# A change to a kernel

A Trainium2 kernel in raw Bass. Each change is traced through the code before it is run; then its result is given, and at the end why.

## The inputs

From the reference program:

~~~python
kernel_name = 'mk_macaron_d2_jaxref_r8_26ffb4'
~~~

The reference program's inputs, by name, type and shape:

~~~text
L0_attn_hidden_states: float32 [16, 256, 128]
L0_attn_attention_mask: int32 [4, 512]
L0_attn_Wq: float32 [128, 128]
L0_attn_bq: float32 [128]
L0_attn_Wqa: float32 [128, 128]
L0_attn_bqa: float32 [128]
L0_attn_Wk: float32 [128, 128]
L0_attn_bk: float32 [128]
L0_attn_Wka: float32 [128, 128]
L0_attn_bka: float32 [128]
L0_attn_Wv: float32 [128, 128]
L0_attn_bv: float32 [128]
L0_attn_gamma: float32 [128]
L0_attn_beta: float32 [128]
L0_ffn_gate_w: float32 [16, 128]
L0_ffn_w_gate_up: float32 [16, 128, 128]
L0_ffn_w_down: float32 [16, 64, 128]
L0_ffn_shared_w_gate: float32 [352, 128]
L0_ffn_shared_w_up: float32 [352, 128]
L0_ffn_shared_w_down: float32 [128, 352]
L0_ffn_shared_gate_w: float32 [1, 128]
L1_attn_Wq: float32 [128, 128]
L1_attn_bq: float32 [128]
L1_attn_Wk: float32 [128, 128]
L1_attn_bk: float32 [128]
L1_ffn_Wr1: float32 [64, 128]
L1_ffn_br1: float32 [64]
L1_ffn_Wr2: float32 [8, 64]
L1_ffn_br2: float32 [8]
L1_ffn_W1: float32 [8, 512, 128]
L1_ffn_b1: float32 [8, 512]
L1_ffn_W2: float32 [8, 128, 512]
L1_ffn_b2: float32 [8, 128]
~~~

## The kernel

This version passes the check below. Parts that the changes do not touch are left out, as marked.

~~~python
import math
from contextlib import ExitStack
import concourse.bass as bass
from concourse import mybir
ALU = mybir.AluOpType
ACT = mybir.ActivationFunctionType
F32 = mybir.dt.float32
F32R = mybir.dt.float32r
U32 = mybir.dt.uint32
AX_X = mybir.AxisListType.X
P = 128
D = 128
TILES = 4
GTOK = TILES * P
SEQ = 256
GROUPS = 8
E0, F0 = 16, 64
PAIRS = E0 // 2
# ... lines 19 to 21 left out
E1, H1 = 8, 512
CH1 = H1 // P
N1 = E1 * CH1
RING = 4
ALL = GROUPS * TILES
SLOTS = GTOK
TOKENS = GROUPS * GTOK
# ... lines 29 to 40 stand in the diff
BIG = 1.0e30
INV = float(D) ** -0.5
# ... lines 43 to 45 left out
W0_COLS = C_SD + len(SH_ROWS) * D
W0_PARTS = 4
# ... lines 48 to 58 stand in the diff
SMALL_COLS = 0
# ... lines 60 to 68 stand in the diff
    with ExitStack() as ctx:
        def sb(name, shape, dt=F32):
            return ctx.enter_context(nc.sbuf_tensor(name, shape, dt))
# ... lines 72 to 78 stand in the diff
                pass
            return high, sb(name + "_low", [P, cols], F32R), raw
        with nc.sbuf_tensor("staged", [P, STAGES, REC], F32R) as staged:
            pass
        w0h, w0l, w0raw = split_weights("w0", W0_COLS)
        with nc.sbuf_tensor("experts_raw", [P, E1, REC], F32) as experts_raw:
            pass
        experts = sb("experts", [P, E1, REC], F32R)
        work = sb("work", [P, 2, RING, GTOK])
        with nc.sbuf_tensor("attn", [P, 2, RING, GTOK], F32) as attn:
# ... lines 89 to 91 left out
        with nc.sbuf_tensor("ysb", [P, 2, BLOCKS, D], F32) as ysb:
            pass
        with nc.sbuf_tensor("sel_raw", [64, PAIRS + 2, P], F32) as sel_raw:
            pass
        sel = sb("sel", [64, PAIRS + 2, P], F32R)
        xn = sb("xn", [P, 2, TILES, D])
        xT = sb("xT", [P, 2, GTOK])
        xh, xl = sb("xh", [P, 2, GTOK], F32R), sb("xl", [P, 2, GTOK], F32R)
# ... lines 100 to 106 stand in the diff
        yT = sb("yT", [P, GTOK])
        hr = sb("hr", [65, GTOK])
        st = sb("st", [P, 2, TILES, 6])
        mv = sb("mv", [P, 2, TILES, 2])
# ... lines 111 to 117 stand in the diff
        hold = sb("hold", [P, 2])
        rt = sb("rt", [P, 8, TILES * (E0 + 1)])
        mx = sb("mx", [P, 8, TILES])
# ... lines 121 to 151 stand in the diff
        YB = [bank[3], bank[4]]
        Y0, CB, TB, RB = bank[4], bank[5], bank[6], bank[6]
# ... lines 154 to 162 stand in the diff
        s_raw1, s_raw2 = sem("s_w1_loaded"), sem("s_w2_loaded")
        s_w12h, s_w12l = sem("s_w12_high"), sem("s_w12_low")
        s_wh, s_wl = sem("s_weights_high"), sem("s_weights_low")
        s_mhalf, s_sel, s_hr1 = sem("s_minus_half"), sem("s_selectors"), sem("s_hr_ones")
        s_bhi, s_blo = sem("s_bias_rows_high"), sem("s_bias_rows_low")
        s_out = sem("s_out")
        s_ve, s_rstd, s_xn = sem("s_var_eps"), sem("s_rstd"), sem("s_xn")
        s_T, s_xh, s_xl = sem("s_xn_transposed"), sem("s_xT_high"), sem("s_xT_low")
        s_ct = sem("s_comb_transposed_copied")
        s_yT, s_xo = sem("s_yT"), sem("s_x_updated_by_ffn")
        s_oT = sem("s_out_transposed")
        r0 = {n: sem("s0_" + n) for n in ("chain", "logits", "d", "exp", "comb", "combT")}
# ... lines 175 to 189 stand in the diff
        m_up, m_he, m_hiA, m_hiD, m_lo, m_Y = (sem("m_" + n) for n in ("up", "gelu_f", "high_act", "high_dve", "low", "down"))
        m_ye, m_yT, m_yo = (sem("m_" + n) for n in ("y_biased", "y_transposed", "y_rows"))
        m_yb = [sem(f"m_y_loaded{p}") for p in (0, 1)]
        A0N = ("ln", "ln_of_1", "one", "two", "ve1", "rstd1", "ve2", "rstd2", "xn", "T", "hT", "q", "k", "qt", "v", "qT", "kT", "l1",
               "d1", "vc", "e1", "wq", "pool", "mixed", "l2", "mixt", "d2", "e2", "w2", "pk")
        a0 = {n: sem("a0_" + n) for n in A0N}
        A1N = ("ln", "ln_of_1", "one", "two", "ve1", "rstd1", "xn", "xnc", "T", "xT", "q", "k", "qT", "kT", "s", "nmax", "e", "a",
               "aT", "aTc", "o")
        a1 = {n: sem("a1_" + n) for n in A1N}
        block = ctx.enter_context(nc.Block())
        def tile_of(g, j):
            return X[:, bass.ds(g * TILES + j, 1), :]
        def group_of(g):
# ... lines 203 to 208 stand in the diff
            if k < PAIRS:
                return w[:, C_D + k * D:C_D + (k + 1) * D]
# ... lines 211 to 219 left out
        def rows(k):
            return P if k < PAIRS else SH_ROWS[k - PAIRS]
        class Chain:
            def __init__(self, eng, s, base, n=0):
                self.eng, self.s, self.base, self.n = eng, s, base, n
            def mark(self, ins):
                self.n += 1
                ins.then_inc(self.s, 1)
            def need(self):
                self.eng.wait_ge(self.s, self.base + self.n)
        def ffn_groups(eng, f, kind, occ, back, finish, then=None, to=None):
# ... lines 231 to 255 left out
        def _(sp):
            sp.dma_start(X[:, 0:TILES, :], x_dram[:, 0:TILES, :]).then_inc(s_x0, 16)
            sp.dma_start(small[:, 0:FIRST_SMALL], small_in[:, 0:FIRST_SMALL]).then_inc(s_small, 16)
            for n in range(W0_PARTS):
                part = slice(n * W0_PART, (n + 1) * W0_PART)
                sp.dma_start(w0raw[:, part], w0_in[:, part]).then_inc(s_raw[n], 16)
# ... lines 262 to 289 stand in the diff
                sp.dma_start(staged[:, t % STAGES, :].bitcast(F32), experts[:, bass.ds(e, 1), :].bitcast(F32))\
                    .then_inc(m_w[t % STAGES], 16)
            def load_y(u, g):
                q = GROUPS * u + g
                if g == 0:
                    for p in (0, 1):
                        done = (MOE_TILES * (u + 1) + 1 - p) // 2
# ... lines 297 to 311 stand in the diff
                    load_y(u, g)
                    if u and g >= 2:
# ... lines 314 to 316 left out
            sp.wait_ge(s_out, 16 * GROUPS)
        @block.gpsimd
        def _(pool):
# ... lines 320 to 323 left out
            def power(s_in, s_done, n, p):
                pool.wait_ge(s_in, n + 1)
                nc.gpsimd.tensor_tensor(rstd[:, p, :], ve[:, p, :], mhalf[:], ALU.pow).then_inc(s_done, 1)
# ... lines 327 to 350 left out
            def step0(n, p, second, norm):
                if norm and second:
                    power(a0["ve2"], a0["rstd2"], n + 1, 1 - p)
                for k in (0, 1):
                    pool.wait_ge(s_w12h, n * 2 + k + 1)
                    high, low = slice(2 * k * H1, (2 * k + 1) * H1), slice((2 * k + 1) * H1, (2 * k + 2) * H1)
                    one = bass.ds(n, 1)
                    nc.gpsimd.tensor_tensor(experts[:, one, low], experts_raw[:, one, low], experts[:, one, high].bitcast(F32),
                                            ALU.subtract).then_inc(s_w12l, 1)
                if norm:
                    if isinstance(n, int) and n == GROUPS - 2:
                        power(s_ve, s_rstd, GROUPS, 0)
                    else:
                        power(a0["ve1"], a0["rstd1"], n + 2, p)
            def step1(n, p, second, norm):
                if norm and second:
# ... lines 367 to 411 stand in the diff
            ffn_groups(pool, 1, 0, 1, ffn0, none)
# ... lines 413 to 418 left out
        def _(act):
            A = nc.scalar.activation
            def w0_high(n):
                part = slice(n * W0_PART, (n + 1) * W0_PART)
                act.wait_ge(s_raw[n], 16)
                A(w0h[:, part], w0raw[:, part], ACT.Copy).then_inc(s_wh, 1)
# ... lines 425 to 474 left out
            def route_rows(u):
                for g in range(GROUPS):
                    q, p = GROUPS * u + g, g % 2
                    act.wait_ge(m_T, q + 1)
                    A(xT[:, p, :], TB[:], ACT.Copy).then_inc(m_xT, 1)
                    act.wait_ge(m_hid, q + 1)
                    if q:
                        act.wait_ge(m_lg, q)
                    A(hr[0:64, :], bank[7][0:64, :], ACT.Gelu, bias=cst("br1", 64)).then_inc(m_ge, 1)
                act.wait_ge(m_below, u + 1)
                A(expd[:], below[:], ACT.Exp).then_inc(m_exp, 1)
            def moe(u):
                route_rows(u)
                def high_x(i):
                    t = MOE_TILES * u + i
                    act.wait_ge(m_gT, t + 1)
                    A(xh[:, t % 2, :], TB[:], ACT.Copy).then_inc(m_xh, 1)
# ... lines 492 to 517 left out
            def attn0():
# ... lines 519 to 525 left out
                def step(n, p, second, norm):
# ... lines 527 to 532 left out
                    for k in (0, 1):
                        high, low = slice(2 * k * H1, (2 * k + 1) * H1), slice((2 * k + 1) * H1, (2 * k + 2) * H1)
# ... lines 535 to 551 left out
            def attn1():
# ... lines 553 to 556 left out
                def step(n, p, second, norm):
# ... lines 558 to 565 left out
                    act.wait_ge(a1["xn"], n + 1)
                    if not (isinstance(n, int) and n < 2):
                        act.wait_ge(a1["o"], n - 1)
                    A(t4(comb_bc[:, p, :]), xn[:, p], ACT.Copy).then_inc(a1["xnc"], 1)
# ... lines 570 to 576 left out
                        ahead1(n + 1, 1 - p)
# ... lines 578 to 585 stand in the diff
            ffn_groups(act, 1, 0, 1, back0, finish0)
# ... lines 587 to 590 left out
        def _(pe):
# ... lines 592 to 596 left out
            def transpose4(dst, src, n=P):
                for j in range(TILES):
                    last = nc.tensor.transpose(dst[0:n, j * P:(j + 1) * P], src(j), ident)
                return last
# ... lines 601 to 689 left out
            def start_a0(n, p):
                pe.wait_ge(a0["hT"], n + 1)
                MM(bank[p][:], cst("wq"), xT[:, p, :], start=True, stop=True).then_inc(a0["q"], 1)
            def keys(n, p):
                MM(bank[2 + p][:], cst("wk"), xT[:, p, :], start=True, stop=True).then_inc(a0["k"], 1)
            def start_a1(n, p):
                pe.wait_ge(a1["xT"], n + 1)
                MM(bank[2 + p][:], cst("wk1"), xT[:, p, :], start=True, stop=True).then_inc(a1["k"], 1)
                if not (isinstance(n, int) and n < 2):
                    pe.wait_ge(a1["two"], n - 1)
                MM(bank[p][:], cst("wq1"), xT[:, p, :], start=True, stop=True).then_inc(a1["q"], 1)
# ... lines 701 to 707 stand in the diff
                    pe.wait_ge(a0["hT"], 1)
                out_T(s_yT, r + 1)
            def route_rows(u):
                def front(g):
                    q, p = GROUPS * u + g, g % 2
# ... lines 713 to 719 stand in the diff
                    pe.wait_ge(m_xT, q + 1)
                    if q:
                        pe.wait_ge(m_ge, q)
                    MM(bank[7][0:64, :], cst("wr1"), xT[:, p, :], start=True, stop=True).then_inc(m_hid, 1)
# ... lines 724 to 733 left out
                    if q:
                        pe.wait_ge(m_pos, q)
# ... lines 736 to 745 left out
            def moe(u):
                pe.wait_ge(s_ones, 1)
# ... lines 748 to 757 stand in the diff
                    n = t * CH1 + c
# ... lines 759 to 798 left out
            def tok_major(dst, src, w, bias=None):
                if bias is not None:
                    row = brow[:, bias, :].unsqueeze(1).broadcast_to([64, TILES, D])
# ... lines 802 to 806 left out
            def attn0():
                tri0, tri1 = cst("tri0"), cst("tri1")
# ... lines 809 to 867 left out
            def attn1():
                def weights_T(n, p):
                    pe.wait_ge(a1["a"], n + 1)
                    for j in range(TILES):
                        for h in (0, 1):
                            at = (j % 2) * SEQ + h * P
# ... lines 874 to 914 left out
            pe.wait_ge(s_hr1, 1)
# ... lines 916 to 922 left out
        def _(dve):
            V = nc.vector
# ... lines 925 to 930 stand in the diff
                V.tensor_tensor(w0l[:, part], w0raw[:, part], w0h[:, part].bitcast(F32), ALU.subtract).then_inc(s_wl, 1)
# ... lines 932 to 934 left out
            def variance(ch, src, p):
# ... lines 936 to 943 left out
                ch.mark(last)
                yield
# ... lines 946 to 954 stand in the diff
                yield from variance(ch, lambda j: tile_of(g, j), p)
                plus_eps(p).then_inc(s_ve, 1)
            def norm_of(m, g, p):
                dve.wait_ge(s_rstd, m + 1)
                normed(lambda j: tile_of(g, j), p).then_inc(s_xn, 1)
            def split(m, p):
                dve.wait_ge(s_xh, m + 1)
                V.tensor_tensor(xl[:, p, :], TB[:], xh[:, p, :].bitcast(F32), ALU.subtract).then_inc(s_xl, 1)
            def tab(i, w):
                return rt[:, i, 0:TILES * w].rearrange("p (j e) -> p j e", j=TILES)
            def route_max(ch, s, r, E, w):
# ... lines 966 to 972 left out
                ins = V.tensor_tensor(tab(0, E), lg[:, :, 0:E], over(rmx[:, 0, :], E), ALU.subtract)
# ... lines 974 to 1046 left out
            def all_of(steps):
                for _ in steps:
                    pass
# ... lines 1050 to 1093 left out
                normed(lambda j: tile_of(n, j), p).then_inc(a1["xn"], 1)
# ... lines 1095 to 1140 left out
            def in_turns(*all_steps):
                left = list(all_steps)
# ... lines 1143 to 1258 left out
            mch = Chain(dve, m_chain, 0)
            def then(ins):
                mch.mark(ins)
                mch.need()
            def route_rows(u):
                def head(g):
                    p = g % 2
                    for j in range(TILES):
                        last = V.bn_stats(st[:, p, j, :], tile_of(g, j))
                    then(last)
                    for j in range(TILES):
                        last = V.bn_aggr(mv[:, p, j, :], st[:, p, j, :])
                    then(last)
# ... lines 1272 to 1282 stand in the diff
                    for j in range(TILES):
                        last = V.max(top[:, g * TILES + j, :], bank[5][:, j * 32:j * 32 + E1])
                    then(last)
# ... lines 1286 to 1291 stand in the diff
                                         top_f[:].unsqueeze(2).broadcast_to([P, 2 * TILES, E1]), ALU.is_equal))
                    ins = V.tensor_tensor(mask[:, p], chosen[:, :, 0, :], chosen[:, :, 1, :], ALU.add)
# ... lines 1294 to 1296 left out
                    V.tensor_tensor(so_far[:, g + 1, :], so_far[:, g, :], in_group[:], ALU.add).then_inc(m_sofar, 1)
                    dve.wait_ge(m_sofar, q + 1)
                def place(g):
                    q = GROUPS * u + g
                    dve.wait_ge(m_rank, q + 1)
# ... lines 1302 to 1334 stand in the diff
                dve.wait_ge(m_exp, u + 1)
                then(V.tensor_reduce(esum[:, 0, :], expd[:], AX_X, ALU.add))
                then(V.reciprocal(esum[:, 1, :], esum[:, 0, :]))
                for k in (0, 1):
                    last = V.scalar_tensor_tensor(share[:, k, :], expd[:, :, k], 0.5, esum[:, 1, :], ALU.mult, ALU.mult)
                then(last)
            def moe(u):
                route_rows(u)
                tile_list(u)
                shares(u)
                def low_x(i):
                    t = MOE_TILES * u + i
                    dve.wait_ge(m_xh, t + 1)
                    V.tensor_tensor(xl[:, t % 2, :], TB[:], xh[:, t % 2, :].bitcast(F32), ALU.subtract).then_inc(m_xl, 1)
                def rows_out(i):
                    t = MOE_TILES * u + i
                    dve.wait_ge(m_yT, t + 1)
# ... lines 1352 to 1359 stand in the diff
                    t = MOE_TILES * u + i
                    n = t * CH1 + c
# ... lines 1362 to 1365 left out
                    else:
# ... lines 1367 to 1396 stand in the diff
            ffn_groups(dve, 1, 0, 1, back0, finish)
# ... lines 1398 to 1401 left out
def kernel(**inputs):
# ... lines 1403 to 1425 left out
    wr2 = np.concatenate([a["L1_ffn_Wr2"].T, a["L1_ffn_br2"][None, :]], axis=0)
    parts = {
# ... lines 1428 to 1441 left out
        "iota": np.broadcast_to(np.tile(np.arange(E1), 2 * TILES), (P, 2 * TILES * E1)),
        "region": np.broadcast_to(np.tile(np.arange(E1) * TOKENS, TILES), (P, TILES * E1)),
# ... lines 1444 to 1449 stand in the diff
    shared_down = np.zeros((len(SH_ROWS) * P, D), np.float32)
    shared_down[:SHARED] = a["L0_ffn_shared_w_down"].T
# ... lines 1452 to 1456 left out
    ], axis=1)
    w1 = a["L1_ffn_W1"].transpose(2, 0, 1).reshape(D, -1)
    w2 = a["L1_ffn_W2"].transpose(0, 2, 1).reshape(E1 * CH1, P, D).transpose(1, 0, 2).reshape(P, -1)
# ... lines 1460 to 1471 stand in the diff
    args.append(nc.dram_tensor("out", arrays["x"].shape, F32, kind="ExternalOutput").ap())
    program(nc, *args)
    r = run(nc, [arrays], core_ids=[0])
    return r.results[0]["out"]
~~~

## The check

Each version is built for the chip and then run in the instruction-level simulator with its race detector on. The run must end, and the outputs must be finite and agree with the reference within bounds. A version can fail by a data race, a semaphore race, a deadlock, NaN or inf, wrong values, a read of memory that it has not written, or a refusal by the build. The simulator fills memory that was never written with NaN and refuses most reads of bytes that still belong to an earlier tile.

## Change 1, to the kernel above

~~~diff
--- before.py
+++ after.py
@@ -29,12 +29,13 @@
 MOE_TILES = (2 * TOKENS + E1 * (SLOTS - 1)) // SLOTS
 BLOCKS = SLOTS // P
 STAGES = 4
-IDX_RING = 8
-XG_RING = 4
+XG_RING = 3
+ROW_RING = 3
+ROW = D + 4
 REC = 4 * H1 + 8
 B1_AT, B2_AT = 4 * H1, 4 * H1 + CH1
-TAB_ROWS = (E1 + 1) * TOKENS
-Y_ROWS = 2 * TOKENS + TAB_ROWS
+SLOT_ROWS = (E1 + 1) * TOKENS
+Y_ROWS = 2 * TOKENS + 2 * SLOTS
 LO = 32
 HI_BY_ACT = (1, 3)
 EPS = 1e-5
@@ -48,11 +49,10 @@
 W0_PART = W0_COLS // W0_PARTS
 SMALL = [
     ("ident", P), ("gate0", E0 + 1), ("tie", TILES * E0),
-    ("wr1", 64), ("wr2", E1), ("br1", 1), ("gamma", 1), ("beta", 1),
-    ("bq", 1), ("bk", 1), ("wq", D), ("wqa", D), ("wk", D), ("wka", D), ("wv", D), ("bqa_row", D),
-    ("bka_row", D), ("bv_row", D), ("wq1", D), ("wk1", D), ("bq1", 1), ("bk1", 1), ("tri0", SEQ),
-    ("tri1", P), ("before", P), ("iota", 2 * TILES * E1), ("region", TILES * E1), ("upto", E1 * E1),
-    ("first_of", MOE_TILES * E1), ("quarter_of", MOE_TILES),
+    ("wr1", 64), ("wr2", E1), ("br1", 1), ("wq1", D), ("wk1", D), ("bq1", 1), ("bk1", 1), ("before", P), ("iota", 2 * TILES * E1), ("region", TILES * E1), ("upto", E1 * E1),
+    ("first_of", MOE_TILES * E1), ("quarter_of", MOE_TILES), ("slot", BLOCKS), ("spare", MOE_TILES * BLOCKS),
+    ("gamma", 1), ("beta", 1), ("bq", 1), ("bk", 1), ("wq", D), ("wqa", D), ("wk", D), ("wka", D), ("wv", D),
+    ("bqa_row", D), ("bka_row", D), ("bv_row", D), ("tri0", SEQ), ("tri1", P),
 ]
 FIRST_SMALL = P + E0 + 1 + TILES * E0
 SMALL_AT = {}
@@ -60,9 +60,9 @@
 for _n, _w in SMALL:
     SMALL_AT[_n] = (SMALL_COLS, _w)
     SMALL_COLS += _w
-def program(nc, x_in, small_in, sel_in, w0_in, w1_in, w2_in, bias_in, ids_in, empty_in, out):
-    tables = [nc.dram_tensor(f"slots{u}", (TAB_ROWS // BLOCKS, 2 * BLOCKS), U32) for u in (0, 1)]
-    normed_rows = nc.dram_tensor("normed_rows", (TOKENS, D), F32)
+ATTN0_AT = SMALL_AT["gamma"][0]
+def program(nc, x_in, small_in, sel_in, w0_in, w1_in, w2_in, bias_in, ids_in, out):
+    slot_rows = nc.dram_tensor("slot_rows", (SLOT_ROWS // BLOCKS, BLOCKS * ROW), F32)
     y_rows = nc.dram_tensor("y_rows", (Y_ROWS, D), F32)
     x_dram = x_in.rearrange("a (b p) d -> p (a b) d", p=P)
     out_dram = out.rearrange("a (b p) d -> p (a b) d", p=P)
@@ -72,7 +72,38 @@
         def sem(name):
             return ctx.enter_context(nc.semaphore(name))
         X = sb("x_sb", [P, GROUPS * TILES, D])
-        small = sb("small_sb", [P, SMALL_COLS])
+        small = sb("small_sb", [P, ATTN0_AT])
+        with ExitStack() as over_attn0:
+            def rsb(name, shape, dt=F32):
+                return over_attn0.enter_context(nc.sbuf_tensor(name, shape, dt))
+            to_row = rsb("to_row", [P, 4, BLOCKS], U32)
+            to_f = rsb("to_f", [P, 2, BLOCKS])
+            dn = rsb("dn", [P, 2, E1])
+            left = rsb("left", [P, 2, MOE_TILES])
+            live = rsb("live", [P, 3, MOE_TILES, BLOCKS])
+            pos = rsb("pos", [P, ROW_RING, TILES, 2], U32)
+            top = rsb("top", [P, ALL, E1])
+            top_at = rsb("top_at", [P, TILES, E1], U32)
+            top_f = rsb("top_f", [P, 2 * TILES])
+            chosen = rsb("chosen", [P, TILES, 2, E1])
+            mask = rsb("mask", [P, 2, TILES, E1])
+            rank = rsb("rank", [P, TILES, E1])
+            at = rsb("at", [P, TILES, 2, E1])
+            pos_f = rsb("pos_f", [P, TILES, 2])
+            in_group = rsb("in_group", [P, E1])
+            below = rsb("below", [P, ALL, E1])
+            expd = rsb("expd", [P, ALL, E1])
+            esum = rsb("esum", [P, 2, ALL])
+            share = rsb("share", [P, 2, ALL])
+            n_int = rsb("n_int", [P, 2, E1], U32)
+            upto_t = rsb("upto_t", [P, E1, E1])
+            cum = rsb("cum", [P, 2, E1])
+            past = rsb("past", [P, MOE_TILES, E1])
+            skip = rsb("skip", [P, MOE_TILES, E1])
+            tile_f = rsb("tile_f", [P, 3, MOE_TILES])
+            tile_u = rsb("tile_u", [P, 2, MOE_TILES], U32)
+        small0 = sb("attn0_sb", [P, SMALL_COLS - ATTN0_AT])
+        brow = sb("brow", [64, 3, D], F32R)
         def split_weights(name, cols):
             high = sb(name + "_high", [P, cols], F32R)
             with nc.sbuf_tensor(name + "_raw", [P, cols], F32) as raw:
@@ -100,7 +131,7 @@
         with nc.sbuf_tensor("ysT", [P, 2, SLOTS], F32) as ysT:
             pass
         combT = sb("combT", [64, 2, GTOK], F32R)
-        with nc.sbuf_tensor("xg", [P, XG_RING, BLOCKS, D], F32) as xg:
+        with nc.sbuf_tensor("xg", [P, XG_RING, BLOCKS, ROW], F32) as xg:
             pass
         comb_bc = sb("comb_bc", [P, 2, GTOK])
         term = sb("term", [P, 2, GTOK])
@@ -111,7 +142,6 @@
         ve = sb("ve", [P, 2, TILES])
         rstd = sb("rstd", [P, 2, TILES])
         mhalf = sb("mhalf", [P, TILES])
-        brow = sb("brow", [64, 3, D], F32R)
         euler = sb("euler", [P, TILES * E1])
         gates = sb("gates", [P, 3, 2 * TILES])
         cm = sb("cm", [P, TILES, P], F32R)
@@ -121,31 +151,11 @@
         rmx = sb("rmx", [P, 8, TILES])
         rsum = sb("rsum", [P, 2, TILES])
         rinv = sb("rinv", [P, 2, TILES])
-        ids = sb("ids", [P, ALL, 2, 2], U32)
-        idx = sb("idx", [P, IDX_RING, 2 * BLOCKS], U32)
-        pos = sb("pos", [P, ALL, 2], U32)
+        ids = sb("ids", [P, ALL], U32)
+        row = sb("row", [P, ROW_RING, TILES, ROW])
+        n_next = sb("n_next", [P, E1 + 1])
         ones = sb("ones", [P, P])
-        top = sb("top", [P, ALL, E1])
-        top_at = sb("top_at", [P, TILES, E1], U32)
-        top_f = sb("top_f", [P, 2 * TILES])
-        chosen = sb("chosen", [P, TILES, 2, E1])
-        mask = sb("mask", [P, 2, TILES, E1])
-        rank = sb("rank", [P, TILES, E1])
-        at = sb("at", [P, TILES, 2, E1])
-        pos_f = sb("pos_f", [P, TILES, 2])
-        in_group = sb("in_group", [P, E1])
         so_far = sb("so_far", [P, GROUPS + 1, E1])
-        below = sb("below", [P, ALL, E1])
-        expd = sb("expd", [P, ALL, E1])
-        esum = sb("esum", [P, 2, ALL])
-        share = sb("share", [P, 2, ALL])
-        n_int = sb("n_int", [P, 2, E1], U32)
-        upto_t = sb("upto_t", [P, E1, E1])
-        cum = sb("cum", [P, 2, E1])
-        past = sb("past", [P, MOE_TILES, E1])
-        skip = sb("skip", [P, MOE_TILES, E1])
-        tile_f = sb("tile_f", [P, 2, MOE_TILES])
-        tile_u = sb("tile_u", [P, 2, MOE_TILES], U32)
         bank = [ctx.enter_context(nc.psum_tensor(f"bank{i}", [P, GTOK], F32)) for i in range(8)]
         GATE, UP = bank[0:2], bank[2:4]
         RINGB = [bank[0], bank[1], bank[2], bank[7]]
@@ -154,9 +164,11 @@
         CB2 = [bank[5], bank[7]]
         def cst(name, rows=P):
             a, w = SMALL_AT[name]
+            if a >= ATTN0_AT:
+                return small0[0:rows, a - ATTN0_AT:a - ATTN0_AT + w]
             return small[0:rows, a:a + w]
         ident = cst("ident")
-        B_ROWS = SMALL_AT["bqa_row"][0]
+        B_ROWS = SMALL_AT["bqa_row"][0] - ATTN0_AT
         s_small, s_small2, s_sel_raw = sem("s_first_small_loaded"), sem("s_small_loaded"), sem("s_sel_loaded")
         s_x0, s_x1 = sem("s_first_x_loaded"), sem("s_x_loaded")
         s_raw = [sem(f"s_w0_raw{n}_loaded") for n in range(W0_PARTS)]
@@ -175,15 +187,13 @@
         s_up, s_silu, s_t, s_u, s_uh, s_ul, s_dn = (sem("s0_" + n) for n in ("up", "silu", "gated", "scaled", "high", "low", "down"))
         s_gate, s_cb = sem("s0_gate"), sem("s0_comb_bc")
         s_ids, s_tail, s_ones = sem("s_ids_loaded"), sem("s_expert_biases_loaded"), sem("s_ones")
-        s_empty = sem("s_tables_empty")
         m_chain, m_x = sem("m_chain"), sem("m_x_updated")
         m_ve, m_rstd, m_xn, m_T, m_xT = (sem("m_" + n) for n in ("var_eps", "rstd", "xn", "transposed", "xT"))
         m_hid, m_ge, m_lg, m_mask, m_rank, m_pos = (sem("m_" + n) for n in ("hidden", "gelu_r", "logits", "mask", "rank", "pos"))
-        m_st = [sem(f"m_xn_stored{p}") for p in (0, 1)]
-        m_tab = [sem(f"m_table{u}_written") for u in (0, 1)]
+        m_rows = [sem(f"m_rows_sent{b}") for b in range(ROW_RING)]
+        m_ids, m_live, m_to = sem("m_row_ids"), sem("m_live_slots"), sem("m_result_rows")
         m_sofar, m_cnt, m_tile, m_below, m_exp = (sem("m_" + n) for n in ("so_far", "counts", "tile_list", "below", "exp"))
         m_w = [sem(f"m_staged{b}") for b in range(STAGES)]
-        m_ix = [sem(f"m_idx{b}") for b in range(IDX_RING)]
         m_xg = [sem(f"m_gathered{b}") for b in range(XG_RING)]
         m_sc = [sem(f"m_scattered{p}") for p in (0, 1)]
         m_gT, m_xh, m_xl = (sem("m_" + n) for n in ("gathered_T", "xg_high", "xg_low"))
@@ -203,6 +213,8 @@
             return X[:, bass.ts(g, TILES), :]
         def t4(ap):
             return ap.rearrange("p (j d) -> p j d", j=TILES)
+        def y_pair(p):
+            return work[:, 1, 2 * p:2 * p + 2, :].rearrange("p a (b k d) -> p (a b) (k d)", k=2, d=D)
         def over(col, n):
             return col.unsqueeze(2).broadcast_to([P, TILES, n])
         def down_w(w, k):
@@ -262,28 +274,26 @@
                 if n == 1:
                     sp.dma_start(sel_raw[:], sel_in).then_inc(s_sel_raw, 16)
             sp.dma_start(X[:, TILES:, :], x_dram[:, TILES:, :]).then_inc(s_x1, 16)
-            sp.dma_start(small[:, FIRST_SMALL:], small_in[:, FIRST_SMALL:]).then_inc(s_small2, 16)
+            sp.dma_start(small[:, FIRST_SMALL:], small_in[:, FIRST_SMALL:ATTN0_AT]).then_inc(s_small2, 16)
+            sp.dma_start(small0[:], small_in[:, ATTN0_AT:]).then_inc(s_small2, 16)
             sp.dma_start(experts_raw[:, :, H1:2 * H1], w1_in.rearrange("p (e c) -> p e c", e=E1)).then_inc(s_raw1, 16)
             sp.dma_start(experts_raw[:, :, 3 * H1:4 * H1], w2_in.rearrange("p (e c) -> p e c", e=E1)).then_inc(s_raw2, 16)
             sp.dma_start(experts[:, :, 4 * H1:].bitcast(F32), bias_in).then_inc(s_tail, 16)
-            sp.dma_start(ids[:].rearrange("p a s c -> p (a s c)"), ids_in).then_inc(s_ids, 16)
-            for table in tables:
-                sp.dma_start(table[:], empty_in).then_inc(s_empty, 16)
-            def store_rows(u, g):
-                q = GROUPS * u + g
-                sp.wait_ge(m_xn, q + 1)
-                rows_of = normed_rows[g * GTOK:(g + 1) * GTOK, :].rearrange("(j p) d -> p j d", p=P)
-                sp.dma_start(rows_of, xn[:, g % 2]).then_inc(m_st[g % 2], 16)
+            sp.dma_start(ids[:], ids_in).then_inc(s_ids, 16)
             def stage(u, i):
                 t = MOE_TILES * u + i
                 if i == 0:
                     sp.wait_ge(m_tile, u + 1)
-                    sp.wait_ge(m_tab[u], 16 * 2 * ALL)
                     sp.wait_ge(s_tail, 16)
-                row = sp.value_load(tile_u[0:1, 0, i:i + 1], min_val=0, max_val=TAB_ROWS // BLOCKS - P)
-                if t >= IDX_RING:
-                    sp.wait_ge(m_sc[t % 2], 16 * BLOCKS * ((t - IDX_RING) // 2 + 1))
-                sp.dma_start(idx[:, t % IDX_RING, :], tables[u][bass.ds(row, P), :]).then_inc(m_ix[t % IDX_RING], 16)
+                    for b in range(ROW_RING):
+                        groups = len(range(b, GROUPS * (u + 1), ROW_RING))
+                        sp.wait_ge(m_rows[b], 16 * 2 * TILES * groups)
+                at_row = sp.value_load(tile_u[0:1, 0, i:i + 1], min_val=0, max_val=SLOT_ROWS // BLOCKS - P)
+                if t >= XG_RING:
+                    sp.wait_ge(m_gT, t - XG_RING + 1)
+                    sp.wait_ge(m_to, t - XG_RING + 1)
+                sp.dma_start(xg[:, t % XG_RING].rearrange("p b d -> p (b d)"), slot_rows[bass.ds(at_row, P), :])\
+                    .then_inc(m_xg[t % XG_RING], 16)
                 e = sp.value_load(tile_u[0:1, 1, i:i + 1], min_val=0, max_val=E1 - 1)
                 if t >= STAGES:
                     sp.wait_ge(m_ye, t - STAGES + 1)
@@ -297,15 +307,12 @@
                         sp.wait_ge(m_sc[p], 16 * BLOCKS * done)
                 if g >= 2:
                     sp.wait_ge(m_x, q - 1)
-                for k in (0, 1):
-                    src = y_rows[k * TOKENS + g * GTOK:k * TOKENS + (g + 1) * GTOK, :].rearrange("(j p) d -> p j d", p=P)
-                    sp.dma_start(t4(work[:, 1, 2 * (g % 2) + k, :]), src).then_inc(m_yb[g % 2], 16)
+                src = y_rows[2 * g * GTOK:2 * (g + 1) * GTOK, :].rearrange("(j p k) d -> p j (k d)", p=P, k=2)
+                sp.dma_start(y_pair(g % 2), src).then_inc(m_yb[g % 2], 16)
             def store_out(g):
                 sp.wait_ge(m_x, GROUPS + g + 1)
                 sp.dma_start(out_dram[:, g * TILES:(g + 1) * TILES, :], group_of(g)).then_inc(s_out, 16)
             for u in (0, 1):
-                for g in range(GROUPS):
-                    store_rows(u, g)
                 for i in range(MOE_TILES):
                     stage(u, i)
                 for g in range(GROUPS):
@@ -367,45 +374,29 @@
                     power(a1["ve1"], a1["rstd1"], n + 1, 1 - p)
             front0(0, 0, 0, 0)
             def route_rows(u):
+                to = slot_rows[:].rearrange("a (b c) -> (a b) c", c=ROW)
                 power(m_ve, m_rstd, GROUPS * u, 0)
+                power(m_ve, m_rstd, GROUPS * u + 1, 1)
                 for g in range(GROUPS):
                     q = GROUPS * u + g
-                    if g + 1 < GROUPS:
-                        power(m_ve, m_rstd, q + 1, 1 - g % 2)
-                    if q == 0:
-                        pool.wait_ge(s_ids, 16)
-                        pool.wait_ge(s_empty, 32)
+                    if g + 2 < GROUPS:
+                        power(m_ve, m_rstd, q + 2, g % 2)
+                    pool.wait_ge(m_ids, q + 1)
                     pool.wait_ge(m_pos, q + 1)
-                    rows_of = tables[u][:].rearrange("a (b c) -> (a b) c", c=2)
-                    for j in range(g * TILES, (g + 1) * TILES):
+                    for j in range(TILES):
                         for k in (0, 1):
-                            nc.gpsimd.indirect_dma_start(rows_of, bass.IndirectOffsetOnAxis(pos[:, j, k:k + 1], 0),
-                                                         ids[:, j, k, :], None).then_inc(m_tab[u], 16)
-            def gather(u, i):
-                t = MOE_TILES * u + i
-                if i == 0:
-                    for p in (0, 1):
-                        pool.wait_ge(m_st[p], 16 * (GROUPS // 2) * (u + 1))
-                pool.wait_ge(m_ix[t % IDX_RING], 16 * (t // IDX_RING + 1))
-                if t >= XG_RING:
-                    pool.wait_ge(m_gT, t - XG_RING + 1)
-                for b in range(BLOCKS):
-                    nc.gpsimd.indirect_dma_start(xg[:, t % XG_RING, b, :], None, normed_rows[:],
-                                                 bass.IndirectOffsetOnAxis(idx[:, t % IDX_RING, 2 * b:2 * b + 1], 0))\
-                        .then_inc(m_xg[t % XG_RING], 16)
+                            nc.gpsimd.indirect_dma_start(to, bass.IndirectOffsetOnAxis(pos[:, q % ROW_RING, j, k:k + 1], 0),
+                                                         row[:, q % ROW_RING, j, :], None).then_inc(m_rows[q % ROW_RING], 16)
             def scatter(u, i):
                 t = MOE_TILES * u + i
+                pool.wait_ge(m_to, t + 1)
                 pool.wait_ge(m_yo, t + 1)
                 for b in range(BLOCKS):
-                    nc.gpsimd.indirect_dma_start(y_rows[:], bass.IndirectOffsetOnAxis(idx[:, t % IDX_RING, 2 * b + 1:2 * b + 2], 0),
+                    nc.gpsimd.indirect_dma_start(y_rows[:], bass.IndirectOffsetOnAxis(to_row[:, t % 4, b:b + 1], 0),
                                                  ysb[:, t % 2, b, :], None).then_inc(m_sc[t % 2], 16)
             def moe(u):
                 route_rows(u)
-                for i in range(XG_RING - 1):
-                    gather(u, i)
                 for i in range(MOE_TILES):
-                    if i + XG_RING - 1 < MOE_TILES:
-                        gather(u, i + XG_RING - 1)
                     scatter(u, i)
             ffn_groups(pool, 0, 0, 0, ffn0, none, to=0)
             attn_groups(pool, step0, lambda n, p: route_exp(GROUPS))
@@ -578,8 +569,8 @@
                 ahead1(0, 0)
                 attn_groups(act, step, transposed)
             front0(0, 0, 0, 0)
-            act.wait_ge(s_small2, 16)
-            A(brow[:].rearrange("p b d -> p (b d)"), small[0:64, B_ROWS:B_ROWS + 3 * D], ACT.Copy).then_inc(s_bhi, 1)
+            act.wait_ge(s_small2, 32)
+            A(brow[:].rearrange("p b d -> p (b d)"), small0[0:64, B_ROWS:B_ROWS + 3 * D], ACT.Copy).then_inc(s_bhi, 1)
             act.wait_ge(s_hr1, 1)
             ffn_groups(act, 0, 0, 0, back0, finish0, to=0)
             attn0()
@@ -701,7 +692,7 @@
             def finish0(m, r, g):
                 down0(r, g % 2, N0 - 1)
                 if m == GROUPS - 1:
-                    pe.wait_ge(s_small2, 16)
+                    pe.wait_ge(s_small2, 32)
                     pe.wait_ge(s_blo, 1)
                     start_a0(0, 0)
                     keys(0, 0)
@@ -713,7 +704,7 @@
                     pe.wait_ge(m_xn, q + 1)
                     if q:
                         pe.wait_ge(m_xT, q)
-                    transpose4(TB, lambda j: xn[:, p, j, :]).then_inc(m_T, 1)
+                    transpose4(TB, lambda j: row[:, q % ROW_RING, j, 0:D]).then_inc(m_T, 1)
                 front(0)
                 for g in range(GROUPS):
                     q, p = GROUPS * u + g, g % 2
@@ -748,10 +739,10 @@
                 route_rows(u)
                 def gathered_T(i):
                     t = MOE_TILES * u + i
-                    pe.wait_ge(m_xg[t % XG_RING], 16 * BLOCKS * (t // XG_RING + 1))
+                    pe.wait_ge(m_xg[t % XG_RING], 16 * (t // XG_RING + 1))
                     if t:
                         pe.wait_ge(m_xl, t)
-                    transpose4(TB, lambda b: xg[:, t % XG_RING, b, :]).then_inc(m_gT, 1)
+                    transpose4(TB, lambda b: xg[:, t % XG_RING, b, 0:D]).then_inc(m_gT, 1)
                 def up(k):
                     i, c = divmod(k, CH1)
                     t = MOE_TILES * u + i
@@ -925,6 +916,7 @@
             V.memset(hr[64:65, :], 1.0).then_inc(s_hr1, 1)
             V.memset(cm[:].bitcast(F32), 0.0).then_inc(s_xo, 1)
             V.memset(so_far[:, 0, :], 0.0).then_inc(s_hr1, 1)
+            V.memset(n_next[:, E1:], 0.0).then_inc(s_hr1, 1)
             def w0_low(n):
                 part = slice(n * W0_PART, (n + 1) * W0_PART)
                 dve.wait_ge(s_wh, n + 1)
@@ -946,9 +938,10 @@
                 ch.need()
             def plus_eps(p):
                 return V.tensor_scalar(ve[:, p, :], mv[:, p, :, 1], EPS, None, ALU.add)
-            def normed(src, p):
+            def normed(src, p, to=None):
+                to = xn[:, p] if to is None else to
                 for j in range(TILES):
-                    last = V.tensor_scalar(xn[:, p, j:j + 1, :], src(j), mv[:, p, j, 0:1], rstd[:, p, j:j + 1],
+                    last = V.tensor_scalar(to[:, j:j + 1, 0:D], src(j), mv[:, p, j, 0:1], rstd[:, p, j:j + 1],
                                            ALU.subtract, ALU.mult)
                 return last
             def stats(ch, m, g, p):
@@ -1272,11 +1265,12 @@
                     plus_eps(p).then_inc(m_ve, 1)
                 def norm(g):
                     q, p = GROUPS * u + g, g % 2
+                    b = q % ROW_RING
                     dve.wait_ge(m_rstd, q + 1)
-                    if q >= 2:
-                        dve.wait_ge(m_st[p], 16 * (q // 2))
-                        dve.wait_ge(m_T, q - 1)
-                    normed(lambda j: tile_of(g, j), p).then_inc(m_xn, 1)
+                    if q >= ROW_RING:
+                        dve.wait_ge(m_rows[b], 16 * 2 * TILES * (q // ROW_RING))
+                        dve.wait_ge(m_T, q - ROW_RING + 1)
+                    normed(lambda j: tile_of(g, j), p, row[:, b]).then_inc(m_xn, 1)
                 def choose(g):
                     q, p = GROUPS * u + g, g % 2
                     dve.wait_ge(m_lg, q + 1)
@@ -1286,6 +1280,8 @@
                     for j in range(TILES):
                         last = V.max_index(top_at[:, j, :], top[:, g * TILES + j, :], bank[5][:, j * 32:j * 32 + E1])
                     then(last)
+                    V.tensor_copy(row[:, q % ROW_RING, :, D].bitcast(U32), ids[:, g * TILES:(g + 1) * TILES])
+                    V.tensor_copy(row[:, q % ROW_RING, :, D + 1].bitcast(U32), top_at[:, :, 0]).then_inc(m_ids, 1)
                     then(V.tensor_copy(top_f[:].rearrange("p (j k) -> p j k", j=TILES), top_at[:, :, 0:2]))
                     iota = cst("iota").rearrange("p (n e) -> p n e", e=E1)
                     then(V.tensor_tensor(chosen[:].rearrange("p j k e -> p (j k) e"), iota,
@@ -1302,33 +1298,52 @@
                     then(V.tensor_tensor(rank[:].rearrange("p j e -> p (j e)"), bank[4][:, 0:TILES * E1], cst("region"), ALU.add))
                     then(V.tensor_tensor(at[:], chosen[:], rank[:].unsqueeze(2).broadcast_to([P, TILES, 2, E1]), ALU.mult))
                     then(V.tensor_reduce(pos_f[:], at[:], AX_X, ALU.add))
-                    V.tensor_copy(pos[:, g * TILES:(g + 1) * TILES, :], pos_f[:]).then_inc(m_pos, 1)
+                    V.tensor_copy(pos[:, q % ROW_RING], pos_f[:]).then_inc(m_pos, 1)
                 if u == 0:
                     dve.wait_ge(s_xo, 1 + 2 * GROUPS)
+                    dve.wait_ge(s_ids, 16)
                 head(0)
+                head(1)
                 norm(0)
                 for g in range(GROUPS):
                     if g + 1 < GROUPS:
-                        head(g + 1)
                         norm(g + 1)
+                    if g + 2 < GROUPS:
+                        head(g + 2)
                     choose(g)
                     place(g)
             def tile_list(u):
                 dve.wait_ge(m_cnt, u + 1)
+                V.tensor_copy(n_next[:, 0:E1], bank[7][:, 0:E1])
                 then(V.tensor_scalar(n_int[:, 0, :], bank[7][:, 0:E1], float(SLOTS - 1), None, ALU.add))
                 then(V.tensor_scalar(n_int[:, 1, :], n_int[:, 0, :], 0xFFFFFFFF - (SLOTS - 1), None, ALU.bitwise_and))
                 then(V.tensor_tensor(upto_t[:], cst("upto").rearrange("p (a b) -> p a b", a=E1),
                                      n_int[:, 1, :].unsqueeze(1).broadcast_to([P, E1, E1]), ALU.mult))
                 then(V.tensor_reduce(cum[:, 0, :], upto_t[:], AX_X, ALU.add))
                 V.tensor_scalar(cum[:, 1, :], n_int[:, 1, :], -1.0, float(TOKENS), ALU.mult, ALU.add)
-                then(V.tensor_tensor(past[:], cst("first_of").rearrange("p (i e) -> p i e", e=E1),
-                                     cum[:, 0, :].unsqueeze(1).broadcast_to([P, MOE_TILES, E1]), ALU.is_ge))
+                first_of = cst("first_of").rearrange("p (i e) -> p i e", e=E1)
+                def over_tiles(ap):
+                    return ap.unsqueeze(1).broadcast_to([P, MOE_TILES, E1])
+                then(V.tensor_tensor(past[:], first_of, over_tiles(cum[:, 0, :]), ALU.is_ge))
                 V.tensor_reduce(tile_f[:, 0, :], past[:], AX_X, ALU.add)
-                then(V.tensor_tensor(skip[:], past[:], cum[:, 1, :].unsqueeze(1).broadcast_to([P, MOE_TILES, E1]), ALU.mult))
+                then(V.tensor_tensor(skip[:], past[:], over_tiles(cum[:, 1, :]), ALU.mult))
                 then(V.tensor_reduce(tile_f[:, 1, :], skip[:], AX_X, ALU.add))
                 V.tensor_scalar(tile_u[:, 1, :], tile_f[:, 0, :], float(E1 - 1), None, ALU.min)
                 V.scalar_tensor_tensor(tile_u[:, 0, :], tile_f[:, 1, :], 1.0 / BLOCKS, cst("quarter_of"), ALU.mult,
                                        ALU.add).then_inc(m_tile, 1)
+                then(V.tensor_tensor(dn[:, 0, :], n_next[:, 1:], n_next[:, 0:E1], ALU.subtract))
+                then(V.tensor_tensor(dn[:, 1, :], dn[:, 0, :], n_int[:, 1, :], ALU.add))
+                then(V.tensor_tensor(skip[:], past[:], over_tiles(dn[:, 1, :]), ALU.mult))
+                then(V.tensor_reduce(left[:, 0, :], skip[:], AX_X, ALU.add))
+                then(V.tensor_scalar(left[:, 1, :], left[:, 0, :], n_next[:, 0:1], None, ALU.add))
+                then(V.scalar_tensor_tensor(left[:, 0, :], first_of[:, :, 0], -1.0, left[:, 1, :], ALU.mult, ALU.add))
+                slot = cst("slot").unsqueeze(1).broadcast_to([P, MOE_TILES, BLOCKS])
+                left_of = left[:, 0, :].unsqueeze(2).broadcast_to([P, MOE_TILES, BLOCKS])
+                spare = cst("spare").rearrange("p (i b) -> p i b", b=BLOCKS)
+                then(V.tensor_tensor(live[:, 0], slot, left_of, ALU.is_lt))
+                V.tensor_scalar(live[:, 1], live[:, 0], -1.0, None, ALU.mult)
+                V.scalar_tensor_tensor(live[:, 2], live[:, 0], 0.0, spare, ALU.is_equal, ALU.mult).then_inc(m_live, 1)
+                dve.wait_ge(m_live, u + 1)
             def shares(u):
                 V.tensor_tensor(below[:], top[:], top[:, :, 0].unsqueeze(2).broadcast_to([P, ALL, E1]),
                                 ALU.subtract).then_inc(m_below, 1)
@@ -1352,8 +1367,24 @@
                     if t >= 2:
                         dve.wait_ge(m_sc[t % 2], 16 * BLOCKS * (t // 2))
                     V.tensor_scalar(ysb[:, t % 2].rearrange("p b d -> p (b d)"), bank[5][:], 1.0, None, ALU.mult).then_inc(m_yo, 1)
+                def result_rows(i):
+                    t = MOE_TILES * u + i
+                    tail = xg[:, t % XG_RING, :, D:D + 2].bitcast(U32)
+                    dve.wait_ge(m_xg[t % XG_RING], 16 * (t // XG_RING + 1))
+                    if t >= 4:
+                        dve.wait_ge(m_sc[t % 2], 16 * BLOCKS * (t // 2 - 1))
+                    mch.mark(V.scalar_tensor_tensor(to_f[:, 0, :], tail[:, :, 1], tile_f[:, 0, i:i + 1], tail[:, :, 0],
+                                                    ALU.is_equal, ALU.subtract))
+                    yield
+                    mch.need()
+                    mch.mark(V.tensor_tensor(to_f[:, 1, :], to_f[:, 0, :], live[:, 1, i, :], ALU.mult))
+                    yield
+                    mch.need()
+                    V.tensor_tensor(to_row[:, t % 4, :], to_f[:, 1, :], live[:, 2, i, :], ALU.add).then_inc(m_to, 1)
                 low_x(0)
+                all_of(result_rows(0))
                 low_x(1)
+                all_of(result_rows(1))
                 NA, ND = len(HI_BY_ACT), CH1 - len(HI_BY_ACT)
                 for k in range(MOE_TILES * CH1):
                     i, c = divmod(k, CH1)
@@ -1367,30 +1398,32 @@
                         V.tensor_scalar(h, he, 1.0, None, ALU.mult).then_inc(m_hiD, 1)
                         dve.wait_ge(m_hiD, t * ND + c // 2 + 1)
                     V.tensor_tensor(l, he, h.bitcast(F32), ALU.subtract).then_inc(m_lo, 1)
-                    if c == 0 and 1 <= i < MOE_TILES - 1:
-                        low_x(i + 1)
+                    if 1 <= i < MOE_TILES - 1:
+                        if c == 0:
+                            low_x(i + 1)
+                            targets = result_rows(i + 1)
+                        next(targets, None)
                     if c == 3 and i:
                         rows_out(i - 1)
                 rows_out(MOE_TILES - 1)
                 for g in range(GROUPS):
                     q = GROUPS * u + g
-                    dve.wait_ge(m_yb[g % 2], 16 * 2 * (q // 2 + 1))
+                    dve.wait_ge(m_yb[g % 2], 16 * (q // 2 + 1))
+                    y = y_pair(g % 2)
                     for j in range(TILES):
                         T = g * TILES + j
-                        y = lambda k: work[:, 1, 2 * (g % 2) + k, j * D:(j + 1) * D]
-                        mch.mark(V.scalar_tensor_tensor(X[:, T, :], y(0), share[:, 0, T:T + 1], X[:, T, :], ALU.mult, ALU.add))
+                        mch.mark(V.scalar_tensor_tensor(X[:, T, :], y[:, j, 0:D], share[:, 0, T:T + 1], X[:, T, :], ALU.mult, ALU.add))
                     mch.need()
                     for j in range(TILES):
                         T = g * TILES + j
-                        y = lambda k: work[:, 1, 2 * (g % 2) + k, j * D:(j + 1) * D]
-                        last = V.scalar_tensor_tensor(X[:, T, :], y(1), share[:, 1, T:T + 1], X[:, T, :], ALU.mult, ALU.add)
+                        last = V.scalar_tensor_tensor(X[:, T, :], y[:, j, D:], share[:, 1, T:T + 1], X[:, T, :], ALU.mult, ALU.add)
                     last.then_inc(m_x, 1)
                 dve.wait_ge(m_x, GROUPS * (u + 1))
             front0(0, 0, 0, 0)
-            dve.wait_ge(s_small2, 16)
+            dve.wait_ge(s_small2, 32)
             dve.wait_ge(s_bhi, 1)
             low = brow[LO:, :, :].rearrange("p b d -> p (b d)")
-            V.tensor_tensor(low, small[LO:64, B_ROWS:B_ROWS + 3 * D], low.bitcast(F32), ALU.subtract).then_inc(s_blo, 1)
+            V.tensor_tensor(low, small0[LO:64, B_ROWS:B_ROWS + 3 * D], low.bitcast(F32), ALU.subtract).then_inc(s_blo, 1)
             ffn_groups(dve, 0, 0, 0, back0, finish, to=0)
             dve.wait_ge(s_xo, 1 + GROUPS)
             attn0()
@@ -1444,6 +1477,9 @@
         "upto": np.broadcast_to(np.tril(np.ones((E1, E1))).reshape(-1), (P, E1 * E1)),
         "first_of": np.broadcast_to(np.repeat(np.arange(MOE_TILES) * SLOTS, E1), (P, MOE_TILES * E1)),
         "quarter_of": np.broadcast_to(np.arange(MOE_TILES) * (SLOTS // BLOCKS), (P, MOE_TILES)),
+        "slot": np.arange(SLOTS).reshape(P, BLOCKS),
+        "spare": 2 * TOKENS + np.tile(np.arange(SLOTS).reshape(P, BLOCKS), MOE_TILES)
+                 + np.repeat(np.arange(MOE_TILES) % 2 * SLOTS, BLOCKS)[None, :],
     }
     small = np.concatenate([np.asarray(parts[n], np.float32) for n, _ in SMALL], axis=1)
     gu = a["L0_ffn_w_gate_up"]
@@ -1460,12 +1496,9 @@
     biases = np.zeros((P, E1, 8), np.float32)
     biases[:, :, 0:CH1] = a["L1_ffn_b1"].reshape(E1, CH1, P).transpose(2, 0, 1)
     biases[:, :, CH1] = a["L1_ffn_b2"].T
-    token = np.arange(TOKENS).reshape(ALL, P).T
-    ids = np.stack([np.stack([token, token + k * TOKENS], axis=-1) for k in (0, 1)], axis=2).astype(np.uint32)
-    empty = np.zeros((TAB_ROWS // BLOCKS, BLOCKS, 2), np.uint32)
-    empty[:, :, 1] = 2 * TOKENS + np.arange(TAB_ROWS).reshape(-1, BLOCKS)
+    ids = (2 * np.arange(TOKENS).reshape(ALL, P).T + 1).astype(np.uint32)
     arrays = {"x": a["L0_attn_hidden_states"], "small_all": small, "sel_of": sel0, "w0_all": w0, "w1_all": w1, "w2_all": w2,
-              "biases_of": biases, "ids_of": ids.reshape(P, -1), "empty_of": empty.reshape(-1, 2 * BLOCKS)}
+              "biases_of": biases, "ids_of": ids}
     arrays = {k: np.ascontiguousarray(v) for k, v in arrays.items()}
     nc = bacc.Bacc("TRN2", target_bir_lowering=False, num_devices=1)
     args = [nc.dram_tensor(n, v.shape, mb.dt.from_np(v.dtype), kind="ExternalInput").ap() for n, v in arrays.items()]
~~~

### Trace

1. Hunks in order.
 - Constants: `XG_RING` becomes 3, `ROW_RING` is 3, `ROW` is 132, `SLOT_ROWS` replaces `TAB_ROWS`, `Y_ROWS` shrinks.
 - `SMALL` is reordered, with `gamma` to `tri1` last; `slot` and `spare` are added.
 - DRAM: `slot_rows` replaces the tables and `normed_rows`; `empty_in` goes.
 - SBUF: `small` is cut; the routing buffers enter `over_attn0`, which closes before `small0` and `brow` are allocated.
 - `xg` gets `ROW` columns; `row` and `n_next` are added; `idx` goes.
 - Semaphores: `m_rows`, `m_ids`, `m_live`, `m_to` come; `m_st`, `m_tab`, `m_ix`, `s_empty` go.
 - SP loads slot rows straight into `xg`, and pairs of y rows into `work`.
 - GpSimd scatters `row`, then results by `to_row`.
 - `s_small2` waits become 32; PE reads `row` and `xg[..., 0:D]`.
 - DVE: `normed` writes `row`, `tile_list` grows, and `result_rows` is added.
 - Host arrays follow.

2. Constants by hand. `MOE_TILES = (8192 + 8*511) // 512 = 12280 // 512 = 23`. `SLOT_ROWS` = 9*4096 = 36864. `Y_ROWS` = 8192 + 1024; `spare` runs from 8192 to 9215, within bounds. `ids` is 2*token+1; k=0 gives (1) - (2t+1) = -2t, and times -1 gives 2t; k=1 gives 2t+1. These match `y_rows[2*g*GTOK:...]` read with `(j p k)`. The indices are sound.

3. `s_small2` now has two DMAs of 16 each, and the shown waits ask for 32, the full count of both. By the Trainium skill's page on DMA, only the full sum says that all data landed. The printed waits ask for that sum.

4. Ring of `row`: `norm(3)` has b=0 and waits `m_rows[0] >= 16*2*4*1 = 128`, which is the eight scatters of group 0, and `m_T >= 1`. The scatter of group q waits `m_ids` and `m_pos` at q+1. `pos[:, q % 3]` is rewritten in `place(q)`, after `norm(q)` waited for `m_rows` of q-3. In the loop, `norm(g + 1)` precedes `choose(g)`, so group 3 waits for group 0's rows, placed already. No cycle appears here, and the ring closes.

5. Power order: Pool does `power` for 0 and 1 first; DVE does `head(0)` and `head(1)` first. At g=0, Pool waits `m_ve >= 3` from `head(2)`, which comes after `norm(1)`, fed by `rstd` already sent. At g=5 it is `head(7)`, and at g=6 none. `rstd[:, p]` for q+2 is written after `head(q+2)`, which DVE issues after `norm(q)` in program order; the q+2 increment on `m_ve` follows `then` waits. Nothing hangs.

6. What is in `slot_rows`? Only slots with a token are written, in 132-float rows, and `row` columns D+2 and D+3 have no printed writer. So the scatter reads unwritten SBUF columns, and `xg` loads unwritten slots (NaN) at u=0 for partly filled tiles. Are the tails safe? They are read as U32, so NaN bits become a large finite integer; times -0 or 0, plus `spare`, gives the spare row. The target rows survive. The payload is less safe: `transpose4(TB, lambda b: xg[..., 0:D])` sends NaN rows through PE. The Trainium skill describes a PE transpose as a matmul against identity and does not say that a NaN in one partition stays in its own column. Open as a possible NaN; the earliest such tile is the first partly filled one.

7. The overlay. `over_attn0` holds the routing buffers; do they all fit under `small0` plus `brow`? The sum in words per partition:
 - `to_row` 16, `to_f` 8, `dn` 16, `left` 46, `live` 276, `pos` 24: 386.
 - `top` 256, `top_at` 32, `top_f` 8, `chosen` 64, `mask` 64, `rank` 32, `at` 64: 906.
 - `pos_f` 8, `in_group` 8, `below` 256, `expd` 256, `esum` 64, `share` 64: 1562.
 - `n_int` 16, `upto_t` 64, `cum` 16: 1658.
 - `past` 184 (1658 to 1842), `skip` 184 (to 2026), `tile_f` 69 (to 2095), `tile_u` 46 (to 2141).
 The total is 2141 words, 8564 bytes before any padding.
 On top: `small0` is 4 + 5*128 + 3*128 + 256 + 128 = 1412 words, and `brow` is 3*128 = 384 (64 partitions, but the bytes are reserved on all). That is 1796 words, 7184 bytes. The routing buffers stick out by 345 words, 1380 bytes.

8. What lies after `brow`? The next allocation is `with nc.sbuf_tensor("staged", [P, STAGES, REC], F32R)`, closed at once, then `w0_high` over it. So `staged` starts at word 1796, and its slot 0 is 2056 words, to 3852. Slot 0 therefore covers the last 46 words of `past`, all of `skip`, `tile_f` and `tile_u`. Were `w0_high` the only neighbour there, its end of use would matter: DVE waits `s_xo` at 1 + 2*GROUPS before routing. `staged`, however, is filled during the MoE itself.

9. Follow t=0, u=0. SP: `sp.wait_ge(m_tile, u + 1)`, `s_tail`, the `m_rows` waits, `value_load(tile_u[0:1, 0, 0:1])`, the `xg` DMA, `value_load(tile_u[0:1, 1, 0:1])`, then `sp.dma_start(staged[:, t % STAGES, :].bitcast(F32), ...)` into slot 0. For t < 4 no wait on `m_ye` holds it. `m_tile` is incremented by the `tile_u[:, 0, :]` instruction. After it DVE still runs `V.tensor_tensor(skip[:], past[:], over_tiles(dn[:, 1, :]), ALU.mult)` and the reduce of `skip`. Does anything order these before the DMA? SP waits neither `m_live` nor `m_chain` in the printed lines, and `m_rows` counts scatters that wait for `m_ids` and `m_pos`, both raised before the list. The DMA write and the DVE write of `skip` are unordered.

10. The same DMA also meets later readers. At t=1 SP does `value_load(tile_u[0:1, 0, 1:2])` while the t=0 DMA is in flight or has landed, with no wait on `m_w[0]` on SP. If landed, the loaded row is a weight's bits, outside `max_val`. `result_rows(i)` reads `tile_f[:, 0, i:i + 1]` through i=22, and the reads near a refill of slot 0, at t=4, 8 and so on, are also unordered with it. No schedule leaves `tile_u` whole for all 23 tiles, since slot 0 is refilled at t=4 and `tile_u` must serve t=5 to 22.

11. Remaining places. `xg` reuse at t=3 waits `m_gT >= 1` and `m_to >= 1`, covering both readers of slot 0. `to_row[:, t % 4]` at t=4 waits `m_sc[0] >= 64`, the scatter of tile 0. `m_to` reaches 23 per pass: two before the loop and `result_rows(2..22)`, whose generator has three pieces over four `next` calls. `load_y` reads 2 KiB runs in step with `y_pair`. These hold.

12. Weighing: the strongest fault is the overlap of `staged` slot 0 with `skip`, `tile_f` and `tile_u`, which nothing orders, from the first staged tile on. It is a conflict on every schedule. The NaN padding and empty slots are a second, less certain fault, showing at a PE transpose of a partly filled tile or at a checked copy. The forecast is a data race between the expert-weight DMA into `staged` and the DVE or SP accesses to the routing lists.

Verdict before the run: it fails with a data race (chance of passing: 7 in 100).

### Result

The version read memory that it had not written, or went out of bounds.

~~~text
RuntimeError: Attempt to read data for sbuf tensor row (id: 75) accessed memory that's partially uninitialized
~~~

## Trying a fix

Step 6 found it: `row` in the message is the tensor whose columns D+2 and D+3 nothing writes, yet each scatter sends all 132. `ROW` must count only written columns. The overhang of steps 7 to 10 also needs cure: only buffers dead at `m_tile` may lie under `staged`.

~~~diff
--- before.py
+++ after.py
@@ -32,5 +32,5 @@
 XG_RING = 3
 ROW_RING = 3
-ROW = D + 4
+ROW = D + 2
 REC = 4 * H1 + 8
 B1_AT, B2_AT = 4 * H1, 4 * H1 + CH1
@@ -82,6 +82,15 @@
             left = rsb("left", [P, 2, MOE_TILES])
             live = rsb("live", [P, 3, MOE_TILES, BLOCKS])
+            top = rsb("top", [P, ALL, E1])
+            below = rsb("below", [P, ALL, E1])
+            expd = rsb("expd", [P, ALL, E1])
+            esum = rsb("esum", [P, 2, ALL])
+            share = rsb("share", [P, 2, ALL])
+            n_int = rsb("n_int", [P, 2, E1], U32)
+            past = rsb("past", [P, MOE_TILES, E1])
+            skip = rsb("skip", [P, MOE_TILES, E1])
+            tile_f = rsb("tile_f", [P, 3, MOE_TILES])
+            tile_u = rsb("tile_u", [P, 2, MOE_TILES], U32)
             pos = rsb("pos", [P, ROW_RING, TILES, 2], U32)
-            top = rsb("top", [P, ALL, E1])
             top_at = rsb("top_at", [P, TILES, E1], U32)
             top_f = rsb("top_f", [P, 2 * TILES])
@@ -92,15 +101,6 @@
             pos_f = rsb("pos_f", [P, TILES, 2])
             in_group = rsb("in_group", [P, E1])
-            below = rsb("below", [P, ALL, E1])
-            expd = rsb("expd", [P, ALL, E1])
-            esum = rsb("esum", [P, 2, ALL])
-            share = rsb("share", [P, 2, ALL])
-            n_int = rsb("n_int", [P, 2, E1], U32)
             upto_t = rsb("upto_t", [P, E1, E1])
             cum = rsb("cum", [P, 2, E1])
-            past = rsb("past", [P, MOE_TILES, E1])
-            skip = rsb("skip", [P, MOE_TILES, E1])
-            tile_f = rsb("tile_f", [P, 3, MOE_TILES])
-            tile_u = rsb("tile_u", [P, 2, MOE_TILES], U32)
         small0 = sb("attn0_sb", [P, SMALL_COLS - ATTN0_AT])
         brow = sb("brow", [64, 3, D], F32R)
~~~

With `ROW` at 130 every scattered column has a writer. The lists used after `m_tile` now end at word 1757 before padding, below `staged` at 1796; the 384 words behind them are dead once SP passes `m_tile` and `m_rows`. No tensor grows. The open risk is the never-written slots of `slot_rows`: their NaN payload passes through `xg` and the PE transpose, and a strict read check or NaN spread there would still fail the run. Chance of passing: 57 in 100.

The patched version produced NaN or inf.

~~~text
NonfiniteError: slot_rows has 16380 nan elements, 24.609375%
~~~

### A second try, on top of the first

The first fault is gone, and another that it hid now shows: `row` passes, and the message names `slot_rows`. Its 16380 elements are 126 rows of 130, and 24.609375% makes the whole 66560, which is 512 rows of 130: one tile of `SLOTS` rows read by the DMA in `stage`, 126 of its slots empty. Only the scatters of `route_rows` write `slot_rows`, one row per chosen slot, so the padding of an expert's last tile is still NaN. The change dropped the `empty_in` fill of the tables, whose indices had pointed every empty slot at a real row. A repair can write all of `slot_rows` before the first scatter. `row` idles until `norm(0)`: cleared, it serves as source for 24 DMAs of 384 table rows, and DVE waits for all 24 before it writes `row`. The wait reaches Pool through `m_ids` and SP through `m_tile`.

~~~diff
--- before.py
+++ after.py
@@ -188,4 +188,6 @@
         s_gate, s_cb = sem("s0_gate"), sem("s0_comb_bc")
         s_ids, s_tail, s_ones = sem("s_ids_loaded"), sem("s_expert_biases_loaded"), sem("s_ones")
+        s_zero, s_clear = sem("s_row_zeroed"), sem("s_slot_rows_cleared")
+        CLEARS = SLOT_ROWS // BLOCKS // (ROW_RING * P)
         m_chain, m_x = sem("m_chain"), sem("m_x_updated")
         m_ve, m_rstd, m_xn, m_T, m_xT = (sem("m_" + n) for n in ("var_eps", "rstd", "xn", "transposed", "xT"))
@@ -281,4 +283,8 @@
             sp.dma_start(experts[:, :, 4 * H1:].bitcast(F32), bias_in).then_inc(s_tail, 16)
             sp.dma_start(ids[:], ids_in).then_inc(s_ids, 16)
+            sp.wait_ge(s_zero, 1)
+            for n in range(CLEARS):
+                part = slot_rows[n * ROW_RING * P:(n + 1) * ROW_RING * P, :].rearrange("(p r) c -> p (r c)", r=ROW_RING)
+                sp.dma_start(part, row[:].rearrange("p r j c -> p (r j c)")).then_inc(s_clear, 16)
             def stage(u, i):
                 t = MOE_TILES * u + i
@@ -918,4 +924,5 @@
             V.memset(so_far[:, 0, :], 0.0).then_inc(s_hr1, 1)
             V.memset(n_next[:, E1:], 0.0).then_inc(s_hr1, 1)
+            V.memset(row[:].rearrange("p r j c -> p (r j c)"), 0.0).then_inc(s_zero, 1)
             def w0_low(n):
                 part = slice(n * W0_PART, (n + 1) * W0_PART)
@@ -1303,4 +1310,5 @@
                     dve.wait_ge(s_xo, 1 + 2 * GROUPS)
                     dve.wait_ge(s_ids, 16)
+                    dve.wait_ge(s_clear, 16 * CLEARS)
                 head(0)
                 head(1)
~~~

Each of the 24 DMAs writes 384 of the 9216 table rows, so no element stays NaN, and zeros in empty slots give finite results that go to spare rows. The second pass finds zeros or older finite rows there. SP waits only on an early DVE memset, so no cycle arises. Two semaphores are added where the change removed more. Risks left are a race in lists used for the first time, or wrong values from the `live` arithmetic. Chance of passing: 77 in 100.

The patched version passed the check.

The runs confirm that both reads needed writers; the passing run, in the simulator and not on a chip, does not prove the reordered routing buffers, which no run tested alone. The fill cures the unwritten slots. It costs 24 more DMAs and holds the first routing pass until all have landed, while the direct load of slot rows, the row ring and the overlay stay.

## Why change 1 failed

The check forbids a DMA's read of memory that nothing has written, and it judges a transfer by all that it reads, not by what its consumers use. Before the change the stored rows were `xn`, `D` columns all written by `normed`.

For the padding, consumers take `0:D` and `D:D + 2`, so on a chip the two stale words would travel and never be used.

The second fault falls under the same rule in DRAM: a buffer loaded in whole tiles but scattered by chosen slot needs a writer for the slots that no token takes. `empty_in` had written the tables in full, and the gather then read only rows of `normed_rows`, which `store_rows` had written in full. No run shows whether stale values in the empty slots would reach a token's result on a chip.

The trace in hindsight. Step 6 quoted the cause, "row columns D+2 and D+3 have no printed writer", and called it an unwritten read, but then pursued NaN in `xg`. Step 12 kept it only as "NaN padding", a second and less certain fault, although the check fails such a read by a DMA.

The order was wrong too. The first scatter comes at g=0. The `staged` overlap needs `tile_list`, and SP's `stage` waits `m_rows` for all eight groups, so the scatter precedes it on every schedule.

Step 6 also looked for the empty slots' failure at the PE transpose. The second run stopped at the load of `slot_rows` itself. Step 11's "2 KiB runs" is wrong as well: `(k d)` is 2*128 floats, so `load_y` reads 1 KiB runs; nothing hung on it.

The overlap of steps 7 to 10 recounts correctly: 2141 words over 1796, ignoring padding. No run reached it in the old layout. The patched version keeps the same 2141 words, but puts last the 384 words that are dead once SP has passed `m_tile` and the `m_rows` waits, so the lists that live on end below `staged`.

To carry over. When a row is padded for a DMA, match every column the DMA reads with a writer, and every row of a table loaded in whole tiles; one without a writer fails this check at the first transfer that reads it, even if no consumer uses it. Rank that read by when it is issued against any later race.
